# A change to a kernel

A Trainium2 kernel in raw Bass. Each change is traced through the code before it is run; then its result is given, and at the end why.

## The inputs

The reference program's inputs, by name, type and shape:

~~~text
x: float32 [32, 128, 128]
itok_B_34_63: int32 [32]
fside_Bx16xSxS_0: float32 [32, 16, 128, 128]
itok_B_6_14: int32 [32]
mask_Bx1xSxS_bk0: bool [32, 1, 128, 128]
L0_cond_W_ada: float32 [128, 256]
L0_cond_b_ada: float32 [256]
L0_cond_Wq: float32 [128, 128]
L0_cond_bq: float32 [128]
L0_cond_Wk: float32 [128, 128]
L0_cond_bk: float32 [128]
L0_cond_Wv: float32 [128, 128]
L0_cond_bv: float32 [128]
L0_cond_Wo: float32 [128, 128]
L0_cond_bo: float32 [128]
L0_cond_W1: float32 [128, 512]
L0_cond_b1: float32 [512]
L0_cond_W2: float32 [512, 128]
L0_cond_b2: float32 [128]
L0_cond_g2: float32 [128]
L0_cond_beta2: float32 [128]
L1_cond_ln_g: float32 [128]
L1_cond_ln_b: float32 [128]
L1_cond_subj_emb: float32 [32, 64]
L1_cond_hyp_w1: float32 [64, 128]
L1_cond_hyp_b1: float32 [128]
L1_cond_hyp_w2: float32 [128, 128]
L1_cond_hyp_b2: float32 [128]
L1_cond_sty_w1: float32 [128, 64]
L1_cond_sty_b1: float32 [64]
L1_cond_sty_w2: float32 [64, 256]
L1_cond_sty_b2: float32 [256]
L1_cond_router_w: float32 [128, 8]
L1_cond_exp_w1: float32 [8, 128, 512]
L1_cond_exp_b1: float32 [8, 512]
L1_cond_exp_w2: float32 [8, 512, 128]
L1_cond_exp_b2: float32 [8, 128]
~~~

## The kernel

This version passes the check below. Parts that the changes do not touch are left out, as marked.

~~~python
from contextlib import ExitStack
import numpy as np
import concourse.bass as bass
from concourse import mybir
ALU = mybir.AluOpType
ACT = mybir.ActivationFunctionType
AX = mybir.AxisListType
F32 = mybir.dt.float32
BF16 = mybir.dt.bfloat16
I32 = mybir.dt.int32
U32 = mybir.dt.uint32
U8 = mybir.dt.uint8
P = 128
NB = 32
# ... lines 15 to 17 left out
E = 8
TOPK = 2
# ... lines 20 to 25 left out
MASKED = -3.0e38
# ... lines 27 to 29 left out
ROW = 138
DEST, GATE = 136, 137
TOKENS = NB * P
REGION = TOKENS + P
MAX_TILES = TOPK * TOKENS // P + E - 1
TILES = -(-MAX_TILES // 4) * 4
NOWHERE = 4 * TOPK * TOKENS
EPS, EPS_T = 1e-5, 1e-8
# ... lines 38 to 41 left out
class At:
    def __init__(self, unit, i, c, count=None):
        self.unit, self.i, self.c = unit, i, c
        self.count = count or (NB if unit == 4 else NB // 2)
# ... lines 46 to 48 left out
    def ring(self, r):
        return self.c % r
    def turn(self, r):
        return self.i * (self.unit // r) + self.c // r
    def __bool__(self):
        return not isinstance(self.i, int) or 0 <= self.v < self.count
# ... lines 55 to 59 left out
    def batch(self, lag):
        return At(4, self.i, self.b - lag)
    def pair(self, ahead):
        return At(2, self.i, (self.b + ahead) // 2)
def wait(eng, sem, value):
    if not isinstance(value, int) or value > 0:
        eng.wait_ge(sem, value)
def wait_first(eng, *options):
    for exists, sem, value in options:
        if exists:
            wait(eng, sem, value)
            return
# ... lines 72 to 78 stand in the diff
        if after and s in after:
            after[s]()
    with eng.Fori(LOOP_FROM, LOOP_TO) as i:
        for b in range(4):
            slot(Slot(i, b))
    for s in range(4 * LOOP_TO, LAST_SLOT + 1):
# ... lines 85 to 93 left out
def build(nc, a, out, phases=3):
    ctx = ExitStack()
    with ctx:
# ... lines 97 to 102 left out
        y_scr = nc.dram_tensor("y_scr", (TOPK * TOKENS + P, P), F32, kind="Internal").ap()
        ident = sb("ident", [P, P])
        ident_b = sb("ident_b", [P, P], BF16)
        before = sb("before", [P, P], BF16)
        ones_b = sb("ones_b", [P, P], BF16)
        m_half = sb("m_half", [P, 4])
        iota_e = sb("iota_e", [P, E])
        iota_p = sb("iota_p", [P, 1])
        dest_tab = sb("dest_tab", [P, NB, TOPK])
# ... lines 112 to 176 left out
        row = sb("row", [P, 4, TOPK, ROW])
        stat_f = sb("stat_f", [P, 2, 6])
        stat_2, stat_3, stat_t = (sb(n, [P, 6]) for n in ("stat_2", "stat_3", "stat_t"))
        mv_f = sb("mv_f", [P, 2, 2, 2])
        mv_2, mv_3, mv_t = (sb(n, [P, 2, 2]) for n in ("mv_2", "mv_3", "mv_t"))
# ... lines 182 to 184 left out
        top8 = sb("top8", [P, 8])
        ix8 = sb("ix8", [P, 8], U32)
        ix_f = sb("ix_f", [P, TOPK])
        gate = sb("gate", [P, 4])
        hot = sb("hot", [P, 2, TOPK, E])
        hot_b = sb("hot_b", [P, E], BF16)
        count = sb("count", [P, E])
        pos = sb("pos", [P, E])
        pick = sb("pick", [P, TOPK, E])
        slot_f = sb("slot_f", [P, TOPK])
        slot_i = sb("slot_i", [P, 4, TOPK], I32)
        def res(n):
            return resid[:, bass.ds(n.v, 1), :].rearrange("p o d -> p (o d)")
# ... lines 198 to 202 left out
        m0, m1, m2 = bank("m0"), bank("m1"), bank("m2")
# ... lines 204 to 212 left out
        (p_xt, p_xb, p_qk, p_v, p_s, p_t, p_pv, p_den, p_ct, p_wo, p_n2, p_up, p_dn, p_zt, p_rr, p_pos) = (
            sem(n) for n in ("p_xt", "p_xb", "p_qk", "p_v", "p_s", "p_t", "p_pv", "p_den", "p_ct", "p_wo", "p_n2",
                             "p_up", "p_dn", "p_zt", "p_rr", "p_pos"))
        (a_xt, a_qk, a_exp, a_c, a_ct, a_h2, a_tanh, a_ht, a_rr, a_gate, a_hf, a_mask,
         a_part) = (
            sem(n) for n in ("a_xt", "a_qk", "a_exp", "a_c", "a_ct", "a_h2", "a_tanh", "a_ht", "a_rr", "a_gate", "a_hf",
                             "a_mask", "a_part"))
        (v_statf, v_xn, v_xb, v_v, v_part, v_s, v_ctx, v_x2, v_n2, v_u, v_gelu, v_x3, v_z, v_statt,
         v_hf, v_route, v_pos) = (
            sem(n) for n in ("v_statf", "v_xn", "v_xb", "v_v", "v_part", "v_s", "v_ctx", "v_x2", "v_n2",
                             "v_u", "v_gelu", "v_x3", "v_z", "v_statt", "v_hf", "v_route", "v_pos"))
        v_gates = sem("v_gates")
        v_mv, v_posc, v_hf3, v_rt = sem("v_mv"), sem("v_posc"), sem("v_hf3"), sem("v_rt")
        (g_rf, g_r2, g_r3, g_rt, g_sub, g_b2) = (sem(n) for n in ("g_rf", "g_r2", "g_r3", "g_rt", "g_sub", "g_b2"))
        g_rows = [sem(f"g_rows{r}") for r in range(4)]
# ... lines 228 to 244 left out
        def _(sp):
            def load(dst, src, sem_):
                sp.dma_start(dst, src).then_inc(sem_, 16)
            load(ints[:], a["ints"].rearrange("(o k) b -> o k b", o=1).broadcast_to((P, 2, NB)), c_loaded)
# ... lines 249 to 252 left out
            load(rows_bc[:], a["rows"].rearrange("(o k) d -> o k d", o=1).broadcast_to((P, 3, P)), w_loaded)
# ... lines 254 to 259 left out
            def load_x(j):
                wait(sp, v_xn, 2 * (j.v - 1))
                settle(sp, j)
                sp.dma_start(x_in[:, j.ring(2)], a["x"][bass.ds(j.v * 2, 2)].rearrange("b t d -> t b d")).then_inc(
                    x_loaded[j.ring(2)], 16)
            def load_mask(j):
                wait(sp, a_mask, j.v - 1)
                settle(sp, j)
                sp.dma_start(mask_u8[:, j.ring(2)], a["mask"][bass.ds(j.v * 2, 2)].rearrange("b q k -> q b k")).then_inc(
                    mask_loaded[j.ring(2)], 16)
            def load_bias(n):
                wait(sp, p_t, 4 * (n.v - 3))
                settle(sp, n)
                for h0 in (0, 8):
                    sp.dma_start(score[:, n.ring(4), h0:h0 + 8],
                                 a["bias"][bass.ds(n.v, 1), h0:h0 + 8].rearrange("o h q k -> q (o h) k")).then_inc(
                        bias_loaded[n.ring(4)], 16)
            def store_parts(j):
                if not isinstance(j.v, int) or j.v >= 2:
                    sp.wait_ge(stack_loaded[j.ring(2)], 16 * 12 * (j.turn(2)))
                settle(sp, j)
                sp.wait_ge(v_part, 4 * (j.v + 1))
                settle(sp, j)
# ... lines 283 to 285 left out
            def load_stack(j):
                r = j.ring(2)
                sp.wait_ge(parts_stored, 32 * (j.v + 1))
                settle(sp, j)
                wait(sp, p_s, 8 * (j.v - 1))
                settle(sp, j)
                base = r * 6 * PART
                for hh in range(2):
                    for s0, n_sl in ((0, 3), (3, 3), (6, 2)):
                        rows = slice(64 * hh + HD * s0, 64 * hh + HD * (s0 + n_sl))
                        q_src = bass.AP(tensor=part_scr.tensor, offset=base + Q_PART[s0] * PART + hh * 64 * 2 * P,
                                        ap=[[0, n_sl], [8 * 2 * P, HD], [1, 8 * 2 * P]])
                        k_src = bass.AP(tensor=part_scr.tensor, offset=base + 3 * PART + hh * 64 * 2 * P,
# ... lines 299 to 304 left out
            def load_experts():
# ... lines 306 to 310 left out
                sp.dma_start(w_e[:, :, X_B2:EXPERT],
                             a["exp_b2"].rearrange("(o e) n -> o e n", o=1).broadcast_to((P, E, P))).then_inc(e_loaded, 16)
# ... lines 313 to 330 left out
            for e in range(PADS_SP, E):
                first = sp.value_load(pad_i[0:1, e:e + 1], min_val=0, max_val=E * REGION - P)
                sp.dma_start(rows_scr[bass.ds(first, P), :], zero_row[:, :]).then_inc(z_rows_sp, 16)
            for r in range(4):
                sp.wait_ge(g_rows[r], 32 * NB // 4)
# ... lines 336 to 339 left out
            def load_rows(n):
                wait(sp, mp_t, n.v - 3)
                settle(sp, n)
                wait(sp, mv_meta, n.v - 3)
                settle(sp, n)
                first = sp.value_load(tab[0:1, 1, bass.ds(n.v, 1)], min_val=0, max_val=E * REGION - P)
                sp.dma_start(rows_in[:, n.ring(4)], rows_scr[bass.ds(first, P), :]).then_inc(rows_loaded[n.ring(4)], 16)
# ... lines 347 to 354 left out
            for c in range(4):
                for k in range(TOPK):
# ... lines 357 to 365 left out
        def _(pool):
# ... lines 367 to 373 left out
            step(nc.gpsimd.memset(ones_b[:], 1.0), 4)
            step(nc.gpsimd.affine_select(out=before[:], in_=ones_b[:], compare_op=ALU.is_gt, fill=0.0, base=0,
                                         pattern=[[1, P]], channel_multiplier=-1), 5)
            step(nc.gpsimd.memset(m_half[:], -0.5), 6)
            step(nc.gpsimd.iota(iota_e[:], pattern=[[1, E]], base=0, channel_multiplier=0,
# ... lines 379 to 381 left out
            step(nc.gpsimd.iota(dest_tab[:], pattern=[[P, NB], [TOKENS, TOPK]], base=0, channel_multiplier=1,
                                allow_small_or_imprecise_dtypes=True), 9)
            step(nc.gpsimd.iota(count[:], pattern=[[REGION, E]], base=0, channel_multiplier=0,
# ... lines 385 to 389 left out
            step(nc.gpsimd.memset(zero_row[:, DEST:DEST + 1], float(NOWHERE)), 14)
            def sub(n, half):
                pool.wait_ge(v_s, 4 * n.v + 2 * half + 2)
                h0 = 8 * half
                sl = score[:, n.ring(4), h0:h0 + 8, :]
                nc.gpsimd.tensor_tensor(sl, sl, top[:, n.ring(2), h0:h0 + 8].unsqueeze(2).broadcast_to((P, 8, P)),
                                        ALU.subtract).then_inc(g_sub, 1)
            def slot(s):
                n = s.batch(3)
                if n:
                    pool.wait_ge(v_x2, 4 * n.v + 4)
                    nc.gpsimd.tensor_tensor(rs_2[:, n.ring(2):n.ring(2) + 1], mv_2[:, n.ring(2), 1:2], m_half[:, 0:1],
                                            ALU.pow).then_inc(g_r2, 1)
                if s.batch(1):
                    sub(s.batch(1), 1)
                if n:
                    wait(pool, v_x3, 4 * (n.v - 1) + 1)
                    nc.gpsimd.tensor_tensor(x_2b[:], res(n), b2_bc, ALU.add).then_inc(g_b2, 1)
                n = s.batch(4)
                if n:
# ... lines 410 to 416 stand in the diff
                    settle(pool, n)
                    for k in range(TOPK):
# ... lines 419 to 426 stand in the diff
                    nc.gpsimd.tensor_tensor(rs_t[:, n.ring(2):n.ring(2) + 1], mv_t[:, n.ring(2), 1:2], m_half[:, 0:1],
                                            ALU.pow).then_inc(g_rt, 1)
                if not s.odd and s.pair(6):
                    j = s.pair(6)
                    pool.wait_ge(v_statf, 4 * j.v + 4)
                    nc.gpsimd.tensor_tensor(rs_f[:, j.ring(2)], mv_f[:, j.ring(2), :, 1], m_half[:, 0:2],
# ... lines 433 to 443 left out
            for k in range(8):
                step(nc.gpsimd.memset(bass.AP(tensor=v_pad, offset=k * 8 * VW + HD,
# ... lines 446 to 448 left out
            for e in range(PADS_POOL):
                nc.gpsimd.indirect_dma_start(rows_scr[:, :], bass.IndirectOffsetOnAxis(ap=pad_i[:, e:e + 1], axis=0),
                                             zero_row[:, :], None).then_inc(z_rows, 16)
            def tile_slot(s):
                n = s.tile(3)
                if n:
                    pool.wait_ge(ma_y, n.v + 1)
                    settle(pool, n)
                    nc.gpsimd.indirect_dma_start(
                        y_scr[:, :], bass.IndirectOffsetOnAxis(ap=dest_i[:, n.ring(4):n.ring(4) + 1], axis=0),
                        y_g[:, n.ring(4)], None, bounds_check=TOPK * TOKENS - 1,
# ... lines 460 to 462 left out
        def _(act):
# ... lines 464 to 470 left out
            once(nc.scalar.activation(shift[:], m1[:, 0:NB], ACT.Identity, bias=cols[:, C_BADA_H:C_BADA_H + 1]))
# ... lines 472 to 492 left out
            def slot(s):
# ... lines 494 to 499 left out
                if n:
                    act.wait_ge(p_rr, n.v + 1)
                    wait(act, g_rows[n.ring(4)], 32 * n.turn(4))
                    nc.scalar.activation(row[:, n.ring(4), :, 0:P + E],
                                         m0[:, 0:P + E].unsqueeze(1).broadcast_to((P, TOPK, P + E)),
                                         ACT.Copy).then_inc(a_rr, 1)
# ... lines 506 to 508 left out
                if not s.odd and s.pair(4):
# ... lines 510 to 514 left out
                    for b in range(2):
                        nc.scalar.activation(x_t[:, j.ring(2), b * P:(b + 1) * P], m0[:, b * P:(b + 1) * P],
                                             ACT.Identity, bias=shift[:, bass.ds(j.v * 2 + b, 1)],
                                             scale=scale1[:, bass.ds(j.v * 2 + b, 1)]).then_inc(a_xt, 1)
                if s.odd and s.pair(3):
# ... lines 520 to 523 left out
                    nc.scalar.activation(qk_f[:, 0:2 * P], m0[:, 0:2 * P], ACT.Identity,
                                         bias=cols[:, C_BQ:C_BQ + 1], scale=float(HD) ** -0.5).then_inc(a_qk, 1)
# ... lines 526 to 531 left out
                if n:
                    act.wait_ge(p_n2, n.v + 1)
                    wait(act, p_up, n.v)
                    nc.scalar.activation(h_2[:], m2[:, 0:P], ACT.Identity, bias=cols[:, C_BETA2:C_BETA2 + 1],
                                         scale=cols[:, C_G2:C_G2 + 1]).then_inc(a_h2, 1)
                if p:
                    exps(p, 1)
                n = s.batch(2)
                if n:
# ... lines 541 to 546 stand in the diff
                    wait(act, v_gelu, n.v)
                    nc.scalar.activation(up_t[:], m2[:, :].rearrange("p (c t) -> p c t", c=NCH), ACT.Tanh,
                                         scale=0.851).then_inc(a_tanh, 1)
                n = s.batch(5)
                if n:
                    act.wait_ge(v_hf, n.v + 1)
                    wait(act, p_rr, n.v)
                    nc.scalar.activation(h_f[:], h_t[:, n.ring(2)], ACT.Identity, bias=coef[:, 2:3],
                                         scale=coef[:, 0:1]).then_inc(a_hf, 1)
                if p:
                    exps(p, 2)
                n = s.batch(4)
                if n:
# ... lines 560 to 569 stand in the diff
                    wait(act, p_s, 8 * (j.v - 1))
                    nc.scalar.activation(mask_b[:, j.ring(2)], mask_u8[:, j.ring(2)], ACT.Copy,
                                         scale=MASKED).then_inc(a_mask, 1)
                if p:
                    exps(p, 3)
            all_slots(act, slot, {-3: style_1, -2: style_2, -1: style_3, 0: style_4, 1: style_5})
            act.wait_ge(t_tab, 2)
            for e in range(PADS_POOL, PADS_SP):
                first = act.value_load(pad_i[0:1, e:e + 1], min_val=0, max_val=E * REGION - P)
                act.dma_start(rows_scr[bass.ds(first, P), :], zero_row[:, :]).then_inc(z_rows_act, 16)
            act.wait_ge(t_tab, TAB_STEPS)
            def tile_slot(s):
# ... lines 582 to 595 left out
                if n:
                    act.wait_ge(mv_y, n.v + 1)
                    wait(act, y_out[n.ring(4)], 16 * n.turn(4))
                    nc.scalar.activation(y_g[:, n.ring(4)], y_b[:, n.ring(2)], ACT.Copy,
                                         scale=gate_m[:, n.ring(4):n.ring(4) + 1]).then_inc(ma_y, 1)
            all_tiles(act, tile_slot)
        @block.vector
        def _(dve):
# ... lines 604 to 608 left out
            def stats_f(j, between=()):
                r = j.ring(2)
                dve.wait_ge(x_loaded[r], 16 * (j.turn(2) + 1))
                settle(dve, j)
# ... lines 613 to 615 left out
                settle(dve, j)
# ... lines 617 to 622 left out
                nc.vector.tensor_scalar(mv_f[:, r, :, 1], mv_f[:, r, :, 1], EPS, None, ALU.add).then_inc(v_statf, 2)
# ... lines 624 to 627 left out
            once(nc.vector.tensor_scalar(pre[:, 0], pre[:, 0], 0.01, 4000.0, ALU.mult, ALU.mult))
            once(nc.vector.tensor_scalar(pre[:, 1], pre[:, 0], cols[:, C_FREQ:C_FREQ + 1], None, ALU.mult))
# ... lines 630 to 634 left out
            once(nc.vector.tensor_scalar(pre[:, 2], pre[:, 1], 1.0 / two_pi, cols[:, C_PHASE:C_PHASE + 1],
                                         ALU.mult, ALU.add))
            once(nc.vector.tensor_scalar(pre[:, 2], pre[:, 2], magic, magic, ALU.add, ALU.subtract))
            once(nc.vector.scalar_tensor_tensor(pre[:, 3], pre[:, 2], -c1, pre[:, 1], ALU.mult, ALU.add))
            once(nc.vector.scalar_tensor_tensor(pre[:, 4], pre[:, 2], -c2, pre[:, 3], ALU.mult, ALU.add))
            once(nc.vector.scalar_tensor_tensor(pre[:, 3], pre[:, 2], -c3, pre[:, 4], ALU.mult, ALU.add))
            dve.wait_ge(pre_dve, 8)
            nc.vector.tensor_scalar(pre[:, 2], cols[:, C_PHASE:C_PHASE + 1].broadcast_to((P, NB)), two_pi, None,
                                    ALU.mult).then_inc(dve_const, 1)
            dve.wait_ge(dve_const, 1)
            nc.vector.tensor_tensor(pre[:, 4], pre[:, 3], pre[:, 2], ALU.add).then_inc(dve_const, 1)
# ... lines 646 to 649 left out
            once(nc.vector.tensor_scalar(scale1[:], m0[:, 0:NB], cols[:, C_BADA_S:C_BADA_S + 1], 1.0,
                                         ALU.add, ALU.add))
            once(nc.vector.tensor_scalar(cols[:, C_BQ:C_BQ + 1], cols[:, C_BQ:C_BQ + 1], float(HD) ** -0.5, None,
                                         ALU.mult))
            once(nc.vector.tensor_scalar(pre[0:NB, 2], ints[0:NB, 1], iota_p[0:NB, 0:1], None, ALU.is_equal))
# ... lines 655 to 662 left out
            def style_4():
                dve.wait_ge(pre_pe, 7)
                style(nc.vector.tensor_scalar(gamma[:, :, 0], t_ps[0][:, 0:NB], cols[:, C_SB2G:C_SB2G + 1], None,
                                              ALU.add))
                style(nc.vector.tensor_scalar(pre[:, 0], gamma[:, :, 0], -1.0, None, ALU.mult))
                style(nc.vector.tensor_tensor(pre[:, 1], pre[:, 0], gamma[:, :, 0], ALU.min))
            def style_5():
                dve.wait_ge(pre_act, 9)
                style(nc.vector.scalar_tensor_tensor(gamma[:, :, 0], gamma[:, :, 0], 0.0, pre[:, 11],
                                                     ALU.max, ALU.add))
                style(nc.vector.tensor_scalar(gamma[:, :, 0], gamma[:, :, 0], EPS_T, None, ALU.add))
                style(nc.vector.tensor_scalar(gamma[:, :, 1], gamma[:, :, 0], -1.0, None, ALU.mult))
            def norm_f(j):
# ... lines 676 to 678 left out
                for b in range(2):
                    nc.vector.tensor_scalar(x_n[:, b], x_in[:, r, b], mv_f[:, r, b, 0:1], rs_f[:, r, b:b + 1],
                                            ALU.subtract, ALU.mult).then_inc(v_xn, 1)
            def scores(n, c, *between):
                between = list(between) + [None] * (4 - len(between))
                if n:
                    if c == 0:
                        dve.wait_ge(bias_loaded[n.ring(4)], 32 * (n.turn(4) + 1))
                        wait(dve, g_sub, 2 * (n.v - 1))
                    dve.wait_ge(p_s, 4 * n.v + c + 1)
                    settle(dve, n)
                for k, step in enumerate(between):
                    if n:
                        h = 4 * c + k
                        ins = nc.vector.tensor_tensor_reduce(
                            score[:, n.ring(4), h, :], s_ps[c % 2][:, k * P:(k + 1) * P], score[:, n.ring(4), h, :],
                            1.0, -3.4e38, ALU.add, ALU.max, top[:, n.ring(2), h:h + 1])
                        if k == 3:
                            ins.then_inc(v_s, 1)
                    if step:
                        step()
            def stats(n, src, st, mv, eps, s_, k):
                if not n:
                    return ()
                def first():
                    if k == 4:
                        dve.wait_ge(s_, k * n.v + 1)
                        settle(dve, n)
                    nc.vector.bn_stats(st[:], src).then_inc(s_, 1)
                def second():
                    dve.wait_ge(s_, k * n.v + k - 2)
                    settle(dve, n)
                    nc.vector.bn_aggr(mv[:, n.ring(2)], st[:]).then_inc(s_, 1)
                def third():
                    dve.wait_ge(s_, k * n.v + k - 1)
                    nc.vector.tensor_scalar(mv[:, n.ring(2), 1:2], mv[:, n.ring(2), 1:2], eps, None,
                                            ALU.add).then_inc(s_, 1)
                return first, second, third
# ... lines 717 to 722 left out
            def b1_part(k):
# ... lines 724 to 727 left out
                    make(nc.vector.memset(sel[:], 0.0))
                src = b1_f[rows]
                for m in range(k):
                    make(nc.vector.tensor_copy(b1_t[rows, m], src))
                    make(nc.vector.tensor_tensor(b1_r[rows, m], src, b1_t[rows, m], ALU.subtract))
                    src = b1_r[rows, m]
# ... lines 734 to 743 stand in the diff
                    dve.wait_ge(g_b2, n.v + 1)
# ... lines 745 to 769 stand in the diff
                    c9 = m1[:, 0:2 * VW].rearrange("p (h c) -> p h c", c=VC)
                    nc.vector.reciprocal(r_den[:], c9[:, :, HD]).then_inc(v_ctx, 1)
                    dve.wait_ge(v_ctx, 2 * n.v + 1)
# ... lines 773 to 796 stand in the diff
                    nc.vector.tensor_tensor(resid[:, bass.ds(j.v * 2, 2), :],
                                            m0[:, 0:2 * P].rearrange("p (b d) -> p b d", b=2),
                                            bo_bc.unsqueeze(1).broadcast_to((P, 2, P)), ALU.add).then_inc(v_xb, 1)
                if s.odd and s.pair(1):
                    j = s.pair(1)
                    dve.wait_ge(p_v, j.v + 1)
                    if isinstance(j.v, int) and j.v == 0:
                        dve.wait_ge(const_ready, CONSTS)
                    for b in range(2):
                        r = (2 * j.c + b) % 4
                        wait(dve, p_pv, 4 * (j.v * 2 + b - 3))
                        dst = bass.AP(tensor=v_pad, offset=r * 2 * 8 * VW,
                                      ap=[[4 * 2 * 8 * VW, P], [8 * VW, 2], [VW + VC, 8], [1, HD]])
                        nc.vector.tensor_tensor(dst, m0[:, b * P:(b + 1) * P].rearrange("p (t h d) -> p t h d", t=2, d=HD),
                                                bv_bc.rearrange("p (t h d) -> p t h d", t=2, d=HD),
                                                ALU.add).then_inc(v_v, 1)
                n = s.batch(5)
                if n:
                    r = n.ring(2)
                    dve.wait_ge(g_rt, n.v + 1)
                    b_n = beta[:, bass.ds(n.v, 1)]
                    wait(dve, a_hf, n.v)
                    nc.vector.tensor_tensor(coef[:, 0:2], gamma[:, bass.ds(n.v, 1), :].rearrange("p o k -> p (o k)"),
                                            rs_t[:, r:r + 1].broadcast_to((P, 2)), ALU.mult).then_inc(v_hf3, 1)
                    dve.wait_ge(v_hf3, n.v + 1)
                    nc.vector.scalar_tensor_tensor(coef[:, 2:3], mv_t[:, r, 0:1], coef[:, 1:2], b_n,
                                                   ALU.mult, ALU.add).then_inc(v_hf, 1)
                n = s.batch(4)
                if n:
                    dve.wait_ge(g_r3, n.v + 1)
                    wait(dve, p_zt, n.v)
                    nc.vector.tensor_scalar(z_3[:], res(n), mv_3[:, n.ring(2), 0:1],
# ... lines 829 to 861 stand in the diff
                    wait(dve, p_dn, n.v)
                    nc.vector.scalar_tensor_tensor(act_1[:], up_t[:], 1.0,
                                                   m2[:, :].rearrange("p (c t) -> p c t", c=NCH),
                                                   ALU.add, ALU.mult).then_inc(v_gelu, 1)
                if s.odd and s.pair(5):
                    norm_f(s.pair(5))
                if s.odd and s.pair(3):
# ... lines 869 to 871 left out
                    nc.vector.tensor_tensor(qk_r[:], qk_f[:], flat[0], ALU.subtract).then_inc(v_part, 2)
                n = s.batch(2)
                if n:
                    dve.wait_ge(p_wo, n.v + 1)
                    nc.vector.tensor_tensor(res(n), m1[:, 0:P], res(n),
                                            ALU.add).then_inc(v_x2, 1)
                scores(s.batch(0), 3, *(stats(n, res(n), stat_2, mv_2, EPS, v_x2, 4) if n else ()))
                if s.odd and s.pair(3):
# ... lines 880 to 882 left out
                    nc.vector.tensor_tensor(flat[2], qk_r[:], flat[1], ALU.subtract).then_inc(v_part, 1)
                n = s.batch(4)
                if n:
                    dve.wait_ge(a_ht, n.v + 1)
                    settle(dve, n)
                chain = list(stats(n, h_t[:, n.ring(2)], stat_t, mv_t, EPS_T, v_statt, 3)) if n else []
# ... lines 889 to 894 left out
            def tile_rounding():
                dve.wait_ge(const_ready, 11)
                nc.vector.tensor_scalar(base_e[:], base_e[:], 0.5 - 0.5 / P, None, ALU.add).then_inc(dve_const, 1)
# ... lines 898 to 905 left out
            dve.wait_ge(v_pos, 2 * NB)
            dve.wait_ge(const_ready, 12)
            table(V.tensor_scalar(pad_f[:], count[:], iota_p[:, 0:1], None, ALU.add))
            table(V.tensor_copy(pad_i[:], pad_f[:]))
            table(V.scalar_tensor_tensor(run[:, 0, 4:], count[:], 1.0 / P, base_e[:], ALU.mult, ALU.add))
            table(V.tensor_scalar(run[:, 0, 4:], run[:, 0, 4:], magic, magic, ALU.add, ALU.subtract))
            for k in range(3):
                table(V.tensor_tensor(run[:, k + 1, 4:], run[:, k, 4:], run[:, k, 4 - 2 ** k:4 + E - 2 ** k], ALU.add))
            table(V.tensor_scalar(past[:, 1], run[:, 0, 4:], -float(P), float(REGION), ALU.mult, ALU.add))
            table(V.tensor_scalar(past[:, 0, 0:E - 1], run[:, 3, 4:3 + E], iota_p[:, 0:1], None, ALU.is_le))
            table(V.tensor_reduce(tc[:, 0:1], past[:, 0, 0:E - 1], AX.X, ALU.add))
            table(V.tensor_tensor(past[:, 2, 0:E - 1], past[:, 0, 0:E - 1], past[:, 1, 0:E - 1], ALU.mult))
            table(V.tensor_reduce(tc[:, 1:2], past[:, 2, 0:E - 1], AX.X, ALU.add))
            table(V.scalar_tensor_tensor(tc[:, 2:3], iota_p[:], float(P), tc[:, 1:2], ALU.mult, ALU.add))
            table(V.tensor_tensor(tc[:, 3:4], tc[:, 2:3], count[:, E - 1:E], ALU.min))
# ... lines 921 to 924 left out
            def fetch_expert(n):
                e = dve.value_load(tab[0:1, 0, bass.ds(n.v, 1)], min_val=0, max_val=E - 1)
                wait(dve, mv_y, n.v - 3)
                nc.vector.tensor_copy(w_now[n.ring(4)], w_e[:, bass.ds(e, 1), :].rearrange("p o f -> p (o f)")).then_inc(
                    mv_w, 1)
            fetch_expert(At(4, 0, 0, TILES))
            def tile_slot(s):
# ... lines 932 to 934 left out
                if n:
                    dve.wait_ge(mp_dn, n.v + 1)
                    wait(dve, ma_y, n.v - 1)
                    nc.vector.tensor_tensor(y_b[:, n.ring(2)], [m0, m1][n.ring(2)][:, 0:P],
                                            w_now[n.ring(4)][:, X_B2:EXPERT], ALU.add).then_inc(mv_y, 1)
                n = s.tile(0)
                if n:
                    r = n.ring(4)
                    dve.wait_ge(rows_loaded[r], 16 * (n.turn(4) + 1))
                    wait(dve, y_out[r], 16 * n.turn(4))
                    nc.vector.tensor_copy(dest_i[:, r:r + 1], rows_in[:, r, DEST:DEST + 1])
                    nc.vector.tensor_copy(gate_m[:, r:r + 1], rows_in[:, r, GATE:GATE + 1]).then_inc(mv_meta, 1)
            all_tiles(dve, tile_slot)
            for c in range(4):
                dve.wait_ge(y_loaded[c], 32)
                for k in range(TOPK):
                    nc.vector.tensor_tensor(resid[:, 8 * c:8 * c + 8, :], resid[:, 8 * c:8 * c + 8, :],
                                            score[:, c, 8 * k:8 * k + 8, :], ALU.add).then_inc(summed, 1)
                    dve.wait_ge(summed, 2 * c + k + 1)
        @block.tensor
        def _(pe):
            mm = nc.tensor.matmul
            pe.wait_ge(c_loaded, 16 * N_C)
            pe.wait_ge(pre_act, 2)
            mm(m0[:, 0:NB], w_ada[:, 0:P], pre[:, 6], start=True, stop=True).then_inc(pre_pe, 1)
            mm(m1[:, 0:NB], w_ada[:, P:2 * P], pre[:, 6], start=True, stop=True).then_inc(pre_pe, 1)
            pe.wait_ge(w_loaded, 16 * N_W)
            pe.wait_ge(pre_dve, 12)
            mm(c_ps[0:64, 0:NB], subj[:], pre[0:NB, 2], start=True, stop=True).then_inc(pre_pe, 1)
            def style_1():
                pe.wait_ge(style_dve, 1)
                mm(t_ps[0][:, 0:NB], hyp_w1, pre[0:64, 3], start=True, stop=True).then_inc(pre_pe, 1)
            def style_2():
                pe.wait_ge(pre_act, 4)
                mm(t_ps[1][:, 0:NB], hyp_w2, pre[:, 7], start=True, stop=True).then_inc(pre_pe, 1)
            def style_3():
                pe.wait_ge(pre_act, 5)
                mm(c_ps[0:64, 0:NB], sty_w1, pre[:, 8], start=True, stop=True).then_inc(pre_pe, 1)
                pe.wait_ge(const_ready, 18)
            def style_4():
                pe.wait_ge(pre_act, 6)
                mm(t_ps[0][:, 0:NB], sty_w2[:, 0:P], pre[0:64, 9], start=True, stop=True).then_inc(pre_pe, 1)
                mm(t_ps[1][:, 0:NB], sty_w2[:, P:2 * P], pre[0:64, 9], start=True, stop=True).then_inc(pre_pe, 1)
# ... lines 978 to 980 left out
            def scores(n, c):
                j_r, b = (n.c // 2) % 2, n.c % 2
                if c == 0:
                    pe.wait_ge(stack_loaded[j_r], 16 * 12 * (n.i + n.c // 4 + 1))
                    pe.wait_ge(a_mask, n.i * 2 + n.c // 2 + 1)
                wait(pe, v_s, 4 * n.v + c - 1)
                ps = s_ps[c % 2]
                mm(ps[:, :], ident_b[:], mask_b[:, j_r, b].unsqueeze(1).broadcast_to((P, 4, P)), start=True, stop=False,
                   skip_group_check=True)
                for k in range(2):
                    pr = 2 * c + k
                    ins = mm(ps[:, k * 2 * P:(k + 1) * 2 * P], q_st[:, j_r, pr, b * P:(b + 1) * P],
                             k_st[:, j_r, :, pr, b * P:(b + 1) * P], start=False, stop=True,
                             skip_group_check=True)
                ins.then_inc(p_s, 1)
            def turn(n, c):
                if c % 2 == 0:
                    pe.wait_ge(g_sub, 2 * n.v + c // 2 + 1)
                wait(pe, a_exp, 4 * n.v + c - 1)
                for k in range(4):
                    ins = pe.transpose(t_ps[c % 2][:, k * P:(k + 1) * P], score[:, n.ring(4), 4 * c + k, :], ident[:])
                ins.then_inc(p_t, 1)
            def values(n, c):
# ... lines 1004 to 1007 left out
                for k in range(4):
                    h = 4 * c + k
                    ins = mm(c_ps[0:VW, (h // 8) * P:(h // 8 + 1) * P], v_pad[:, n.ring(4), h // 8, h % 8, :],
                             prob[:, c % 2, k * P:(k + 1) * P], start=(h % 8 == 0), stop=(h % 8 == 7))
                ins.then_inc(p_pv, 1)
            def slot(s):
                n, p = s.batch(0), s.batch(1)
                if p:
                    turn(p, 0)
                if n:
                    scores(n, 0)
                rr6 = (s.batch(6), a_rr, s.batch(6).v + 1)
# ... lines 1020 to 1027 left out
                if s.odd and s.pair(3):
                    j = s.pair(3)
                    pe.wait_ge(a_xt, 2 * j.v + 2)
                    wait_first(pe, rr6, zt5, (True, v_xb, s.pair(3).v + 1))
                    mm(m0[:, 0:2 * P], w_q, x_t[:, j.ring(2)], start=True, stop=True)
                    mm(m0[:, 2 * P:4 * P], w_k, x_t[:, j.ring(2)], start=True, stop=True).then_inc(p_qk, 1)
# ... lines 1034 to 1040 stand in the diff
                if p:
                    values(p, 0)
                if s.batch(3):
                    d = s.batch(3)
                    pe.wait_ge(v_n2, d.v + 1)
                    wait(pe, v_x3, 4 * (d.v - 1) + 1)
                    pe.transpose(m2[:, 0:P], n_2[:], ident[:]).then_inc(p_n2, 1)
                if p:
                    turn(p, 1)
                if n:
                    scores(n, 1)
# ... lines 1052 to 1056 left out
                    ins.then_inc(p_xb, 1)
                if s.odd and s.pair(1):
                    j = s.pair(1)
                    wait_first(pe, (s.pair(3), a_qk, 2 * s.pair(3).v + 2), rr6, zt5)
                    for b in range(2):
                        ins = mm(m0[:, b * P:(b + 1) * P], x_t[:, j.ring(2), b * P:(b + 1) * P], w_v,
# ... lines 1063 to 1070 stand in the diff
                    pe.wait_ge(a_h2, d.v + 1)
                    mm(m2[:, :], b1_p[:], sel[:].rearrange("p c t -> p (c t)"), start=True, stop=False,
                       skip_group_check=True)
                    for c in range(NCH):
                        ins = mm(m2[:, c * P:(c + 1) * P], w_1[:, c * P:(c + 1) * P], h_2[:], start=False, stop=True,
                                 skip_group_check=True)
# ... lines 1077 to 1079 left out
                if p:
                    turn(p, 2)
                if n:
                    scores(n, 2)
                if s.batch(4):
                    d = s.batch(4)
                    pe.wait_ge(v_z, d.v + 1)
                    wait_first(pe, (not s.odd and s.pair(4), v_xb, s.pair(4).v + 1),
                               (s.odd and s.pair(1), v_v, 2 * s.pair(1).v + 2), rr6, zt5)
                    pe.transpose(m0[:, 0:P], z_3[:], ident[:]).then_inc(p_zt, 1)
# ... lines 1090 to 1095 stand in the diff
                if p:
                    turn(p, 3)
                if n:
                    scores(n, 3)
                if s.batch(5):
                    d = s.batch(5)
                    pe.wait_ge(a_hf, d.v + 1)
# ... lines 1103 to 1114 stand in the diff
                    for c in range(NCH):
                        ins = mm(m2[:, 0:P], act_1[:, c], w_2[:, c], start=(c == 0), stop=(c == NCH - 1))
                    ins.then_inc(p_dn, 1)
                if p:
                    values(p, 3)
            all_slots(pe, slot, {-3: style_1, -2: style_2, -1: style_3, 0: style_4,
                                 2: lambda: pe.wait_ge(b1_ready, B1_STEPS)})
            pe.wait_ge(t_tab, TAB_STEPS - 1)
            mm(c_ps[0:1, 0:P], tc[:, 0:1], ident[:], start=True, stop=True)
            mm(c_ps[0:1, P:2 * P], tc[:, 3:4], ident[:], start=True, stop=True).then_inc(mp_tab, 1)
            pe.wait_ge(t_tab, TAB_STEPS)
            pe.wait_ge(e_loaded, 16 * N_E)
            def tile_slot(s):
                n = s.tile(1)
                if n:
# ... lines 1130 to 1132 left out
                    for c in range(NCH):
                        ins = mm(s_ps[n.ring(2)][:, c * P:(c + 1) * P], w_now[n.ring(4)][:, X_W1 + c * P:X_W1 + (c + 1) * P],
# ... lines 1135 to 1137 left out
                if n:
                    pe.wait_ge(rows_loaded[n.ring(4)], 16 * (n.turn(4) + 1))
# ... lines 1140 to 1142 left out
                if n:
                    pe.wait_ge(ma_relu, n.v + 1)
                    wait(pe, mv_y, n.v - 1)
                    for c in range(NCH):
                        ins = mm([m0, m1][n.ring(2)][:, 0:P], hid[:, n.ring(2), c],
# ... lines 1148 to 1190 left out
~~~

## The check

Each version is built for the chip and then run in the instruction-level simulator with its race detector on. The run must end, and the outputs must be finite and agree with the reference within bounds. A version can fail by a data race, a semaphore race, a deadlock, NaN or inf, wrong values, a read of memory that it has not written, or a refusal by the build. The simulator fills memory that was never written with NaN and refuses most reads of bytes that still belong to an earlier tile.

## Change 1, to the kernel above

~~~diff
--- before.py
+++ after.py
@@ -72,7 +72,7 @@
 def settle(eng, n):
     if not isinstance(n.i, int):
         eng.nop(nofuse=True)
-FIRST_SLOT, LOOP_FROM, LOOP_TO, LAST_SLOT = -4, 2, 6, 38
+FIRST_SLOT, LOOP_FROM, LOOP_TO, LAST_SLOT = -4, 2, 6, 37
 def all_slots(eng, slot, after=None):
     for s in range(FIRST_SLOT, 4 * LOOP_FROM):
         slot(Slot(s // 4, s % 4))
@@ -410,7 +410,9 @@
                     pool.wait_ge(v_x3, 4 * n.v + 4)
                     nc.gpsimd.tensor_tensor(rs_3[:, n.ring(2):n.ring(2) + 1], mv_3[:, n.ring(2), 1:2], m_half[:, 0:1],
                                             ALU.pow).then_inc(g_r3, 1)
-                n = s.batch(7)
+                if s.batch(0):
+                    sub(s.batch(0), 0)
+                n = s.batch(6)
                 if n:
                     pool.wait_ge(v_gates, 2 * n.v + 2)
                     pool.wait_ge(v_pos, 2 * n.v + 2)
@@ -419,8 +421,6 @@
                         nc.gpsimd.indirect_dma_start(
                             rows_scr[:, :], bass.IndirectOffsetOnAxis(ap=slot_i[:, n.ring(4), k:k + 1], axis=0),
                             row[:, n.ring(4), k, :], None).then_inc(g_rows[n.ring(4)], 16)
-                if s.batch(0):
-                    sub(s.batch(0), 0)
                 n = s.batch(4)
                 if n:
                     pool.wait_ge(v_statt, 3 * n.v + 3)
@@ -541,6 +541,10 @@
                     act.wait_ge(p_ct, n.v + 1)
                     wait(act, p_wo, n.v)
                     nc.scalar.activation(ctx_t[:], m1[:, 0:P], ACT.Copy).then_inc(a_ct, 1)
+                n = s.batch(6)
+                if n:
+                    act.wait_ge(v_route, 3 * n.v + 2)
+                    nc.scalar.activation(gate[:, 1:2], gate[:, 0:1], ACT.Tanh, scale=0.5).then_inc(a_gate, 1)
                 n = s.batch(3)
                 if n:
                     act.wait_ge(p_up, n.v + 1)
@@ -560,10 +564,6 @@
                     act.wait_ge(p_zt, n.v + 1)
                     nc.scalar.activation(h_t[:, n.ring(2)], m0[:, 0:P], ACT.Identity, bias=cols[:, C_LNB:C_LNB + 1],
                                          scale=cols[:, C_LNG:C_LNG + 1]).then_inc(a_ht, 1)
-                n = s.batch(6)
-                if n:
-                    act.wait_ge(v_route, 3 * n.v + 2)
-                    nc.scalar.activation(gate[:, 1:2], gate[:, 0:1], ACT.Tanh, scale=0.5).then_inc(a_gate, 1)
                 if s.odd and s.pair(1):
                     j = s.pair(1)
                     act.wait_ge(mask_loaded[j.ring(2)], 16 * (j.turn(2) + 1))
@@ -734,10 +734,6 @@
                 make(nc.vector.tensor_copy(b1_p[rows], src))
                 make(nc.vector.tensor_copy(sel[rows], ident_b[rows, rows].unsqueeze(2).broadcast_to((NCH, NCH, P))))
             def slot(s):
-                n = s.batch(7)
-                if n:
-                    dve.wait_ge(p_pos, n.v + 1)
-                    nc.vector.tensor_tensor(pos[:], m1[:, 0:E], count[:], ALU.add).then_inc(v_posc, 1)
                 n = s.batch(4)
                 if n:
                     dve.wait_ge(p_dn, n.v + 1)
@@ -745,25 +741,51 @@
                     wait(dve, v_z, n.v)
                     nc.vector.scalar_tensor_tensor(res(n), m2[:, 0:P], 0.5,
                                                    x_2b[:], ALU.mult, ALU.add).then_inc(v_x3, 1)
-                n = s.batch(7)
-                if n:
-                    dve.wait_ge(v_posc, 5 * n.v + 1)
-                    nc.vector.tensor_tensor(count[:], m1[:, E:2 * E], count[:], ALU.add).then_inc(v_pos, 1)
                 n = s.batch(4)
-                scores(s.batch(0), 0, *(stats(n, res(n), stat_3, mv_3, EPS, v_x3, 4) if n else ()))
+                first, second, third = stats(n, res(n), stat_3, mv_3, EPS, v_x3, 4) if n else (None, None, None)
+                n = s.batch(6)
+                if n:
+                    lg = row[:, n.ring(4), 0, P:P + E]
+                    def largest(n=n, lg=lg, also=first):
+                        if also:
+                            also()
+                        dve.wait_ge(a_rr, n.v + 1)
+                        settle(dve, n)
+                        nc.vector.max(top8[:], lg).then_inc(v_rt, 1)
+                    def find(n=n, lg=lg, also=second):
+                        if also:
+                            also()
+                        dve.wait_ge(v_rt, 4 * n.v + 1)
+                        settle(dve, n)
+                        nc.vector.max_index(ix8[:], top8[:], lg).then_inc(v_rt, 1)
+                        wait(dve, a_gate, n.v)
+                        nc.vector.tensor_tensor(gate[:, 0:1], top8[:, 1:2], top8[:, 0:1],
+                                                ALU.subtract).then_inc(v_route, 2)
+                    def to_float(n=n, also=third):
+                        if also:
+                            also()
+                        dve.wait_ge(v_rt, 4 * n.v + 2)
+                        nc.vector.tensor_copy(ix_f[:], ix8[:, 0:TOPK]).then_inc(v_rt, 1)
+                    def one_hot(n=n):
+                        dve.wait_ge(v_rt, 4 * n.v + 3)
+                        nc.vector.tensor_tensor(hot[:, n.ring(2)], ix_f[:].unsqueeze(2).broadcast_to((P, TOPK, E)),
+                                                iota_e[:].unsqueeze(1).broadcast_to((P, TOPK, E)),
+                                                ALU.is_equal).then_inc(v_rt, 1)
+                    scores(s.batch(0), 0, largest, find, to_float, one_hot)
+                else:
+                    scores(s.batch(0), 0, first, second, third)
                 n = s.batch(3)
                 if n:
                     dve.wait_ge(g_r2, n.v + 1)
                     wait(dve, p_n2, n.v)
                     nc.vector.tensor_scalar(n_2[:], res(n), mv_2[:, n.ring(2), 0:1],
                                             rs_2[:, n.ring(2):n.ring(2) + 1], ALU.subtract, ALU.mult).then_inc(v_n2, 1)
-                n = s.batch(7)
-                if n:
-                    dve.wait_ge(a_gate, n.v + 1)
-                    wait(dve, g_rows[n.ring(4)], 32 * n.turn(4))
-                    for k in range(TOPK):
-                        nc.vector.tensor_scalar(row[:, n.ring(4), k, GATE:GATE + 1], gate[:, 1:2], k - 0.5, 0.5,
-                                                ALU.mult, ALU.add).then_inc(v_gates, 1)
+                n = s.batch(6)
+                if n:
+                    dve.wait_ge(v_rt, 4 * n.v + 4)
+                    wait(dve, p_pos, n.v)
+                    nc.vector.tensor_tensor(hot_b[:], hot[:, n.ring(2), 0], hot[:, n.ring(2), 1],
+                                            ALU.add).then_inc(v_route, 1)
                 n = s.batch(2)
                 if n:
                     dve.wait_ge(p_den, n.v + 1)
@@ -773,24 +795,7 @@
                     wait(dve, p_ct, n.v)
                     nc.vector.tensor_tensor(ctx_n[:].rearrange("p (h d) -> p h d", d=HD), c9[:, :, 0:HD],
                                             r_den[:].unsqueeze(2).broadcast_to((P, H, HD)), ALU.mult).then_inc(v_ctx, 1)
-                n = s.batch(7)
-                if n:
-                    hot_n = hot[:, n.ring(2)]
-                    def pick_rows(n=n, hot_n=hot_n):
-                        nc.vector.tensor_tensor(pick[:], hot_n, pos[:].unsqueeze(1).broadcast_to((P, TOPK, E)),
-                                                ALU.mult).then_inc(v_posc, 1)
-                    def sum_rows(n=n):
-                        dve.wait_ge(v_posc, 5 * n.v + 2)
-                        nc.vector.tensor_reduce(slot_f[:], pick[:], AX.X, ALU.add).then_inc(v_posc, 1)
-                    def put_dest(n=n):
-                        nc.vector.tensor_copy(row[:, n.ring(4), :, DEST],
-                                              dest_tab[:, bass.ds(n.v, 1), :]).then_inc(v_posc, 2)
-                    def put_rows(n=n):
-                        dve.wait_ge(v_posc, 5 * n.v + 5)
-                        nc.vector.tensor_copy(slot_i[:, n.ring(4)], slot_f[:]).then_inc(v_pos, 1)
-                    scores(s.batch(0), 1, pick_rows, sum_rows, put_dest, put_rows)
-                else:
-                    scores(s.batch(0), 1)
+                scores(s.batch(0), 1)
                 if not s.odd and s.pair(4):
                     j = s.pair(4)
                     dve.wait_ge(p_xb, j.v + 1)
@@ -829,33 +834,37 @@
                                             rs_3[:, n.ring(2):n.ring(2) + 1], ALU.subtract, ALU.mult).then_inc(v_z, 1)
                 n = s.batch(6)
                 if n:
-                    lg = row[:, n.ring(4), 0, P:P + E]
-                    dve.wait_ge(a_rr, n.v + 1)
-                    settle(dve, n)
-                    nc.vector.max(top8[:], lg).then_inc(v_rt, 1)
-                    def find(n=n, lg=lg):
-                        dve.wait_ge(v_rt, 4 * n.v + 1)
-                        settle(dve, n)
-                        nc.vector.max_index(ix8[:], top8[:], lg).then_inc(v_rt, 1)
-                        wait(dve, a_gate, n.v)
-                        nc.vector.tensor_tensor(gate[:, 0:1], top8[:, 1:2], top8[:, 0:1],
-                                                ALU.subtract).then_inc(v_route, 2)
-                    def to_float(n=n):
-                        dve.wait_ge(v_rt, 4 * n.v + 2)
-                        nc.vector.tensor_copy(ix_f[:], ix8[:, 0:TOPK]).then_inc(v_rt, 1)
-                    def one_hot(n=n):
-                        dve.wait_ge(v_rt, 4 * n.v + 3)
-                        nc.vector.tensor_tensor(hot[:, n.ring(2)], ix_f[:].unsqueeze(2).broadcast_to((P, TOPK, E)),
-                                                iota_e[:].unsqueeze(1).broadcast_to((P, TOPK, E)),
-                                                ALU.is_equal).then_inc(v_rt, 1)
-                    def both_hot(n=n):
-                        dve.wait_ge(v_rt, 4 * n.v + 4)
-                        wait(dve, p_pos, n.v)
-                        nc.vector.tensor_tensor(hot_b[:], hot[:, n.ring(2), 0], hot[:, n.ring(2), 1],
-                                                ALU.add).then_inc(v_route, 1)
-                    scores(s.batch(0), 2, find, to_float, one_hot, both_hot)
+                    dve.wait_ge(p_pos, n.v + 1)
+                    if s.batch(2):
+                        dve.wait_ge(p_ct, s.batch(2).v + 1)
+                    nc.vector.tensor_tensor(pos[:], m1[:, 3 * P:3 * P + E], count[:], ALU.add).then_inc(v_posc, 1)
+                    dve.wait_ge(v_posc, 5 * n.v + 1)
+                    nc.vector.tensor_tensor(count[:], m1[:, 3 * P + E:3 * P + 2 * E], count[:], ALU.add).then_inc(v_pos, 1)
+                n = s.batch(6)
+                if n:
+                    hot_n = hot[:, n.ring(2)]
+                    def pick_rows(n=n, hot_n=hot_n):
+                        nc.vector.tensor_tensor(pick[:], hot_n, pos[:].unsqueeze(1).broadcast_to((P, TOPK, E)),
+                                                ALU.mult).then_inc(v_posc, 1)
+                    def sum_rows(n=n):
+                        dve.wait_ge(v_posc, 5 * n.v + 2)
+                        nc.vector.tensor_reduce(slot_f[:], pick[:], AX.X, ALU.add).then_inc(v_posc, 1)
+                    def put_dest(n=n):
+                        nc.vector.tensor_copy(row[:, n.ring(4), :, DEST],
+                                              dest_tab[:, bass.ds(n.v, 1), :]).then_inc(v_posc, 2)
+                    def put_rows(n=n):
+                        dve.wait_ge(v_posc, 5 * n.v + 5)
+                        nc.vector.tensor_copy(slot_i[:, n.ring(4)], slot_f[:]).then_inc(v_pos, 1)
+                    scores(s.batch(0), 2, pick_rows, sum_rows, put_dest, put_rows)
                 else:
                     scores(s.batch(0), 2)
+                n = s.batch(6)
+                if n:
+                    dve.wait_ge(a_gate, n.v + 1)
+                    wait(dve, g_rows[n.ring(4)], 32 * n.turn(4))
+                    for k in range(TOPK):
+                        nc.vector.tensor_scalar(row[:, n.ring(4), k, GATE:GATE + 1], gate[:, 1:2], k - 0.5, 0.5,
+                                                ALU.mult, ALU.add).then_inc(v_gates, 1)
                 n = s.batch(3)
                 if n:
                     dve.wait_ge(a_tanh, n.v + 1)
@@ -1034,7 +1043,7 @@
                 if s.batch(2):
                     d = s.batch(2)
                     pe.wait_ge(a_c, d.v + 1)
-                    wait_first(pe, (s.batch(7), v_pos, 2 * s.batch(7).v + 1), (s.batch(3), v_x2, 4 * s.batch(3).v + 1))
+                    wait_first(pe, (s.batch(3), v_x2, 4 * s.batch(3).v + 1))
                     for t in range(2):
                         ins = pe.transpose(m1[:, t * VW:(t + 1) * VW], ctx_u[:, t * P:(t + 1) * P], ident[0:VW, 0:VW])
                     ins.then_inc(p_den, 1)
@@ -1063,8 +1072,13 @@
                                  start=True, stop=True)
                     ins.then_inc(p_v, 1)
                 if s.batch(2):
-                    d = s.batch(2)
-                    pe.wait_ge(v_ctx, 2 * d.v + 2)
+                    pe.wait_ge(v_ctx, 2 * s.batch(2).v + 2)
+                if s.batch(6):
+                    d = s.batch(6)
+                    pe.wait_ge(v_route, 3 * d.v + 3)
+                    mm(m1[:, 3 * P:3 * P + E], before[:], hot_b[:], start=True, stop=True)
+                    mm(m1[:, 3 * P + E:3 * P + 2 * E], ones_b[:], hot_b[:], start=True, stop=True).then_inc(p_pos, 1)
+                if s.batch(2):
                     pe.transpose(m1[:, 0:P], ctx_n[:], ident[:]).then_inc(p_ct, 1)
                 if s.batch(3):
                     d = s.batch(3)
@@ -1090,6 +1104,8 @@
                 if s.batch(2):
                     d = s.batch(2)
                     pe.wait_ge(a_ct, d.v + 1)
+                    if s.batch(6):
+                        pe.wait_ge(v_pos, 2 * s.batch(6).v + 1)
                     mm(m1[:, 0:P], ctx_t[:], w_o, start=True, stop=True).then_inc(p_wo, 1)
                 if p:
                     values(p, 2)
@@ -1103,12 +1119,6 @@
                     wait_first(pe, (s.batch(4), a_ht, s.batch(4).v + 1), rr6)
                     pe.transpose(m0[:, 0:P], h_f[:], ident[:])
                     mm(m0[:, P:P + E], h_f[:], w_r, start=True, stop=True).then_inc(p_rr, 1)
-                if s.batch(6):
-                    d = s.batch(6)
-                    pe.wait_ge(v_route, 3 * d.v + 3)
-                    wait_first(pe, (s.batch(2), v_x2, 4 * s.batch(2).v + 1), (s.batch(7), v_pos, 2 * s.batch(7).v + 1))
-                    mm(m1[:, 0:E], before[:], hot_b[:], start=True, stop=True)
-                    mm(m1[:, E:2 * E], ones_b[:], hot_b[:], start=True, stop=True).then_inc(p_pos, 1)
                 if s.batch(3):
                     d = s.batch(3)
                     pe.wait_ge(v_gelu, d.v + 1)
~~~

### Trace

1. The hunks in order.
- LAST_SLOT goes 38 → 37.
- Pool: `sub(batch(0), 0)` moves above the row scatter, and the scatter's lag goes 7 → 6 (row, slot_i, v_gates, v_pos, g_rows).
- ACT: the gate Tanh moves up to just after `ctx_t` (gate, v_route, a_gate).
- DVE slot head: the batch(7) pos/count adds are removed.
- DVE scores 0: stats_3 is merged with max, max_index, to_float and one_hot. `hot_b` then comes after n_2, and the gate writes leave.
- DVE scores 1: becomes plain.
- DVE scores 2: pos/count now read m1 at column 3P, then pick, sum, dest and slot_i, then the gates.
- PE p_den: the v_pos option is dropped.
- PE: the position matmuls move between the v_ctx wait and the p_ct transpose, into m1[:, 384:400].
- PE p_wo: gains a v_pos wait; the old position matmuls with their wait_first are removed.

2. Slots. With lag 6, batch 0 is routed in slot 6 and batch 31 in slot 37, so the new LAST_SLOT holds the last one. The loop covers slots 8 to 23; slot 8 has batch(6) = 2, so every looped index is valid. No printed use of batch(7) remains.

3. Counts per batch.
- v_route: 2 (gate difference) + 1 (hot_b) = 3.
- v_rt: max, max_index, copy, one_hot = 4.
- v_posc: 1 + 1 + 1 + 2 = 5.
- v_pos: count 1 + put_rows 1 = 2.
- v_gates: 2.

For batch 0: `v_route, 3*n.v+2` is 2, PE's is 3, `v_posc` 5n+1 is 1, 5n+5 is 5, and Pool waits for v_pos 2 and v_gates 2. For batch 31, PE waits for 96 and Pool for 64 and 64. All match, and each semaphore has one incrementing engine.

4. Merged stats. Does v_x3 keep its order? `largest` calls `first` before max, `find` calls `second`, and `to_float` calls `third`. So increments 2, 3 and 4 of v_x3 follow increment 1 from the residual add, each behind its own wait. At slots 36 and 37 batch(4) is empty, `also` is None, and the routing still runs. At slot 4 batch(6) is empty and the else arm passes the three stats.

5. Does a cycle arise in slot 6?
- DVE: x3, scores 0 with routing, n_2, hot_b, ctx, scores 1, z_3, then waits for p_pos and p_ct.
- PE: scores 0, p_den, scores 1, p_xb, waits for v_ctx and v_route, positions, p_ct, scores 2, z transpose, then p_wo waiting for a_ct and v_pos.
- hot_b precedes PE's wait; p_pos and p_ct precede scores 2 on PE; the count add precedes scores 2 on DVE.
- z_3 precedes DVE's wait, so v_z is met.
- a_rr needs p_rr from the previous slot.
- ACT's Tanh needs only v_route 2 from scores 0, and a_ct stands before it. The gates on DVE follow.

No cycle is found.

6. Pool order: r3 waits for v_x3 4n+4 (scores 0); sub half 0 waits for v_s 4n+2 (scores 1); the scatter waits for v_gates (after scores 2); r_t waits for the end of the slot. This follows DVE's order. g_r3 is issued before that sub, so z_3 is not held up by the scatter.

7. Row reuse. `put_dest` and `put_rows` now stand before DVE's own `wait(dve, g_rows[...])`. Could they overwrite a row the scatter of batch n-4 still reads? DVE passed `a_rr, n.v + 1` in `largest`, and ACT issued that copy after `wait(act, g_rows[n.ring(4)], 32 * n.turn(4))`. For batch 4 that is 32, both full scatters of batch 0. The Trainium skill (DMA) says the full increment means the data has landed, so slot_i and DEST are free too.

8. Same-engine reads on DVE. hot_b waits for v_rt 4n+4. pick reads pos after `v_posc, 5 * n.v + 1`. sum and put_rows wait for 5n+2 and 5n+5. pos of batch n+1 reads count of batch n: DVE waits for p_pos n+2, PE raised it after v_route 3(n+1)+3, and that hot_b follows the count add of batch n on the in-order DVE queue. gate[:, 1] of batch n-1 is read before the gate difference of batch n, so ACT's next Tanh comes after that read.

9. m1 space and bits. A bank holds 512 fp32; the new columns 384 to 399 fit, clear of 0:P and of c9's two printed transposes, each at most 128 wide. `start=True` clears bits over the bank, not data (the Trainium skill, PSUM), and every m1 group here is complete in one instruction. So the p_ct transpose leaves the position sums in place.

10. PE writes to m1 against readers. c9's reads end by v_ctx 2d+2, before the position matmuls. DVE reads positions only after p_ct too, so neither preceding PE write is still running. The following write, p_wo, waits for a_ct and v_pos 2n+1; the count add is the last reader and gives that increment. p_den in the next slot waits for v_x2, whose add follows count on DVE. This accounts for the dropped v_pos option.

11. The tail. In slots 34 to 37 batch(2) is empty, so p_wo's v_pos wait is absent, and so is p_ct. May positions of batch 29 (slot 35) overwrite those of 28 under read? PE waits for v_route 3·29+3 = 90, raised by hot_b of 29, which DVE issues after count of 28. The VectorE queue is strict FIFO, and DVE had also passed the v_posc wait in put_rows of 28, beyond count in that queue. Closed.

12. ACT against DVE on m1. After p_ct, ACT copies m1[:, 0:P] while DVE may read m1[:, 384:400]; DVE waits for p_ct, not a_ct, so nothing orders the two. Both are reads, and no byte is written, so no value depends on their order. The Trainium skill (PSUM) says a real chip reports a collision even for two reads of one bank and quadrant. Whether the simulator's detector counts two reads is not shown; this stays the open risk.

13. Operands: the adds have one PSUM input and one SBUF input, Pool touches no PSUM, and the matmuls keep their shapes. No new buffer is made.

14. Forecast: no missing order against a write, no wrong count and no cycle was found. The riskiest new access is DVE's read of m1[:, 384:400] amid the attention output work; the p_pos and p_ct waits and the v_pos wait before p_wo close it against PE. The unordered pair of reads with ACT leaves a bank conflict as the main way to fail. A pass is the more likely outcome.

Verdict before the run: it passes the check (chance of passing: 69 in 100).

### Result

The version failed with a data race.

~~~text
PsumBankConflict: PSUM bank conflict (core 0): DVE READ(m1) and the earlier Activation READ(m1) both use PSUM bank 6, partitions 0-31, and nothing orders them: the earlier instruction is Activation instruction #83 and engine DVE is only synchronized with Activation instructions through #80.
Prior Instruction I-1733 : ACT Activation wait:S[p_wo]>=4 out=[dt.float32@ctx_t_set:[[128, 128], [1, 128]]] in=[dt.float32@m1_set:[[512, 128], [1, 128]], 0, 1, 0] func=ActivationFunctionType.Copy  update:S[a_ct]++1
Current Instruction I-3246 : DVE TensorTensor wait:S[p_ct]>=5 out=[dt.float32@pos_set:[[8, 128], [1, 8]]] in=[dt.float32@m1_set+384:[[512, 128], [1, 8]], dt.float32@count_set:[[8, 128], [1, 8]]] op=AluOpType.add  update:S[v_posc]++1
~~~

## Trying a fix

Step 12 found this pair: in slot 6 ACT's `ctx_t` copy (p_wo>=4) and DVE's `pos` add (p_ct>=5) both read bank 6 for lack of an `a_ct` wait. DVE must wait for `a_ct`, whose increment completes the copy and already implies `p_ct`.

~~~diff
--- before.py
+++ after.py
@@ -837,5 +837,5 @@
                     dve.wait_ge(p_pos, n.v + 1)
                     if s.batch(2):
-                        dve.wait_ge(p_ct, s.batch(2).v + 1)
+                        dve.wait_ge(a_ct, s.batch(2).v + 1)
                     nc.vector.tensor_tensor(pos[:], m1[:, 3 * P:3 * P + E], count[:], ALU.add).then_inc(v_posc, 1)
                     dve.wait_ge(v_posc, 5 * n.v + 1)
~~~

The `a_ct` wait puts both position reads behind ACT's copy and, through it, behind the `p_ct` transpose. ACT's next copy waits for the previous `p_wo`, which follows `v_pos`. No count changes. A cycle is the new risk: in the printed lines ACT issues `ctx_t` before its wait on this routing, and PE raises `p_ct` before scores 2, so none appears. Left-out ACT waits and a later fault hidden by this stop remain. Chance of passing: 86 in 100.

The patched version passed the check.

The run confirms that the `a_ct` wait closes the conflict and that no later fault stops this version; the patched version was not run on a chip. It cures the fault, since DVE's reads now follow ACT's copy, and adds no more order than that pair needs. It gives up the overlap of the copy with these reads. By the printed lines, a `v_pos` wait before `ctx_t` on ACT could order them the other way.

## Why change 1 failed

PSUM is guarded by bank × quadrant, not by address, reads against reads included; the rule stands in the message and in the Trainium skill (PSUM).

Before the change, the position matmuls waited for `v_x2` of batch(2), whose add follows `p_wo` and so `a_ct`. DVE's position reads also stood at the head of the next slot, behind that add in DVE's own queue. The change moved them to before scores 2, ahead of the add.

A chip would be harmed if the reads overlap in time: that page measures `PSUM_COLLISION`, with mostly wrong data. The overlap on a chip is not run.

The trace in hindsight. Step 12 reached the exact pair, and went wrong with "no byte is written, so no value depends on their order". The PSUM page that it cites says the opposite for one bank and quadrant: colliding readers mostly get wrong data, even on disjoint columns. The step left the collision as an unknown of the detector.

Step 14 repeated the slip: it named the new m1 read as riskiest, closed it only "against PE", and forecast a pass with an unordered pair outstanding. The removed `wait_first` with `v_x2` of batch(2), and the old place of the reads behind DVE's own `v_x2` add, would have shown what had kept ACT's copy ahead. Step 10 considered the removed v_pos option but not this one. The counts in steps 3 and 11 recompute correctly.

To carry over. When a change moves data into spare columns of a PSUM bank that is in use, order every pair of accesses by different engines to that bank and quadrant, reads against reads included. For each removed wait and each moved access, list which other engine's accesses the wait or the old place had also ordered.
